# A change to a kernel

A Trainium2 kernel in raw Bass. Each change is traced through the code before it is run; then its result is given, and at the end why.

## The inputs

From the reference program:

~~~python
kernel_name = 'mk_seq_preln_d1_jaxref_r4_71c0b6'
~~~

The reference program's inputs, by name, type and shape:

~~~text
L0_attn_X: float32 [8, 512, 256]
L0_attn_Wq: float32 [256, 1024]
L0_attn_Wk: float32 [256, 256]
L0_attn_Wv: float32 [256, 256]
L0_attn_Wo: float32 [1024, 256]
L0_ffn_ln1_g: float32 [256]
L0_ffn_ln1_b: float32 [256]
L0_ffn_w1: float32 [1024, 256]
L0_ffn_b1: float32 [1024]
L0_ffn_ln2_g: float32 [1024]
L0_ffn_ln2_b: float32 [1024]
L0_ffn_w2: float32 [256, 1024]
L0_ffn_b2: float32 [256]
~~~

## The kernel

This version passes the check below. Parts that the changes do not touch are left out, as marked.

~~~python
from contextlib import ExitStack
import concourse.bass as bass
from concourse import mybir
P = 128
F32 = mybir.dt.float32
F32R = mybir.dt.float32r
BF16 = mybir.dt.bfloat16
ALU = mybir.AluOpType
ACT = mybir.ActivationFunctionType
AX_X = mybir.AxisListType.X
WINDOW = 64
SINK = 4
HD = 64
LN_EPS = 1e-5
MASKED = -1.0e30
TINY = 1.1754943508222875e-38
BIG = 3.0e38
def layer_kernel(nc, X, Wq, Wk, Wv, Wo, ln1_g, ln1_b, w1, b1, ln2_g, ln2_b, w2, b2, out):
    B, T, D = X.shape
    NH = Wq.shape[1] // HD
    NKV = Wk.shape[1] // HD
    REP = NH // NKV
    HID = w1.shape[0]
    NQ = T // P
    KD = D // P
    KF = HID // P
    KO = NH * HD // P
# ... lines 28 to 35 stand in the diff
    assert T % P == 0 and REP == 4 and NQ == 4 and KD == 2 and P == 2 * WINDOW
    x_tiles = X.rearrange("b (n p) d -> p (b n) d", p=P)
    out_tiles = out.rearrange("b (n p) d -> p (b n) d", p=P)
    ctx = ExitStack()
    with ctx:
        def sb(name, shape, dt=F32, scope=ctx):
            return scope.enter_context(nc.sbuf_tensor(name, shape, dt))
        def sem(name):
            return ctx.enter_context(nc.semaphore(name))
        x_all = sb("x_all", [P, B * NQ, D])
        wq_hi, wq_lo = (sb(f"wq_{s}", [P, KD, NH * HD], F32R) for s in ("hi", "lo"))
        wk_hi, wk_lo = (sb(f"wk_{s}", [P, KD, NKV * HD], F32R) for s in ("hi", "lo"))
        wv_hi, wv_lo = (sb(f"wv_{s}", [P, KD, NKV * HD], F32R) for s in ("hi", "lo"))
        wo_hi, wo_lo = (sb(f"wo_{s}", [P, KO, D], F32R) for s in ("hi", "lo"))
        t1T = sb("t1T", [P, KD, HID], F32R)
        t2T = sb("t2T", [P, KF, D], F32R)
        x_stats = sb("x_stats", [P, B * NQ, 6])
        lnb1 = sb("lnb1", [P, KD])
        lnb2 = sb("lnb2", [P, KF])
        mask_first = sb("mask_first", [P, P])
        mask_rest = sb("mask_rest", [P, KEYS])
        ident = sb("ident", [P, P])
# ... lines 58 to 67 left out
        with setup:
            st_wq = sb("st_wq", [P, KD, NH * HD], scope=setup)
            st_wk = sb("st_wk", [P, KD, NKV * HD], scope=setup)
            st_wv = sb("st_wv", [P, KD, NKV * HD], scope=setup)
            st_wo = sb("st_wo", [P, KO, D], scope=setup)
            st_w1 = sb("st_w1", [P, KF, D], scope=setup)
            st_w2 = sb("st_w2", [P, KD, HID], scope=setup)
# ... lines 75 to 82 left out
            tern = sb("tern", [P, 2, KF * D], BF16, scope=setup)
        attn = ExitStack()
        with attn:
            stats = sb("stats", [P, NQ, 6], scope=attn)
# ... lines 87 to 104 stand in the diff
        ffn = ExitStack()
        with ffn:
            bias1 = sb("bias1", [P, HID], scope=ffn)
            bias2 = sb("bias2", [P, D], scope=ffn)
# ... lines 109 to 119 left out
            fx_hi, fx_lo = (sb(f"fx_{s}", [P, 2, D], F32R, ffn) for s in ("hi", "lo"))
# ... lines 121 to 126 left out
            ht_hi, ht_lo = (sb(f"ht_{s}", [P, HID], F32R, ffn) for s in ("hi", "lo"))
        psum = ExitStack()
        with psum:
            ps_score = [psum.enter_context(nc.psum_tensor(f"ps_score{i}", [P, 512], F32)) for i in range(2)]
# ... lines 131 to 137 stand in the diff
            ps_th = [psum_ffn.enter_context(nc.psum_tensor(f"ps_th{i}", [P, 512], F32)) for i in range(2)]
            ps_tx = psum_ffn.enter_context(nc.psum_tensor("ps_tx", [P, 512], F32))
            ps_o = psum_ffn.enter_context(nc.psum_tensor("ps_o", [P, 512], F32))
        x_loaded = sem("x_loaded")
# ... lines 142 to 151 left out
        tT_ready = sem("tT_ready")
# ... lines 153 to 156 left out
        rstd_ready = sem("rstd_ready")
        xn_ready = sem("xn_ready")
        job_mm = sem("job_mm")
        job_hi = sem("job_hi")
# ... lines 161 to 176 stand in the diff
        fbias_mm = sem("fbias_mm")
        f_chain = sem("f_chain")
        f_pow_in = sem("f_pow_in")
        f_pow_out = sem("f_pow_out")
# ... lines 181 to 193 left out
        scale2_ready = sem("scale2_ready")
        th_mm = sem("th_mm")
        th_hi = sem("th_hi")
        th_free = sem("th_free")
# ... lines 198 to 208 stand in the diff
        NEXT_JOBS = sum(j[2] == 1 for j in ORDER)
        NEXT_HIS = sum(j[2] == 1 for j in HI_ORDER)
        assert JOBS % 2 == 0 and KO == 2 * NKV and NQ == NKV == 4
        PRE, FIRST, MID, LAST, DRAIN = range(5)
        ON = {-1: (MID, LAST, DRAIN), 0: (FIRST, MID, LAST), 1: (PRE, FIRST, MID)}
        def has(phase, rel):
            return phase in ON[rel]
        def at(b, per_batch, offset):
            return b[0] * per_batch + (b[1] * per_batch + offset)
        def jobs_of(phase, s):
            return [j for j in JOBS_AT.get(s, []) if has(phase, j[2])]
        def job_offset(phase, job):
            n = [j for j in ORDER if has(phase, j[2])].index(job)
            return n + (JOBS if phase == PRE else NEXT_JOBS if phase == FIRST else
                        NEXT_JOBS - 4 if phase in (MID, LAST) else -4)
        def hi_offset(phase, job):
            n = [j for j in HI_ORDER if has(phase, j[2])].index(job)
            return n + (HIS if phase == PRE else NEXT_HIS)
        def job_done(phase, b, kind, i):
            job = [j for j in ORDER if j[:2] == (kind, i)][0]
            if job[2] == 1:
                before = {FIRST: PRE, MID: MID, LAST: MID}[phase]
                return at(b, JOBS, job_offset(before, job) - JOBS + 3)
            return at(b, JOBS, job_offset(phase, job) + 3)
        PAIRS = 2 * UNITS
        HALOS = UNITS - NKV
        ALL_JOBS = B * JOBS
# ... lines 236 to 254 left out
        block = ctx.enter_context(nc.Block())
        @block.sync
        def _(sp):
            sp.dma_start(st_w1[:, :, :], w1.rearrange("(n p) d -> p n d", p=P)).then_inc(w_loaded[1], 16)
            sp.dma_start(st_w2[:, :, :], w2.rearrange("(n p) h -> p n h", p=P)).then_inc(w_loaded[2], 16)
            with nc.allow_non_contiguous_dma(reason="per-partition vectors of the layer norms"):
                sp.dma_start(lnb1[:, :], ln1_b.rearrange("(k p) -> p k", p=P)).then_inc(w_loaded[3], 16)
                sp.dma_start(lnb2[:, :], ln2_b.rearrange("(k p) -> p k", p=P)).then_inc(w_loaded[3], 16)
            with sp.Fori(0, B) as b:
                sp.wait_ge(x_loaded, b * 16 + 16)
                sp.dma_start(x_all[:, bass.ds(b * NQ, NQ), :], x_tiles[:, bass.ds(b * NQ, NQ), :])\
# ... lines 266 to 279 stand in the diff
                sp.dma_start(dst[:, :], src.partition_broadcast(P)).then_inc(ffn_loaded, 16)
            with sp.Fori(0, B) as c:
                for j in range(4):
                    sp.wait_ge(o_free, c * 4 + (1 + j + 1))
                    sp.dma_start(out_tiles[:, bass.ds(c * 4 + j, 1), :], f_out[:, j:j + 1, :])\
                      .then_inc(stored[j], 16)
            for j in range(4):
                sp.wait_ge(stored[j], 16 + 16 * B)
        @block.gpsimd
        def _(pool):
            def pool_gate():
                pool.tensor_tensor(gate[:, 0:1], ones[:, 0:1], ones[:, 0:1], ALU.mult)
            n = [0]
            def link(ins):
                n[0] += 1
                ins.then_inc(pool_consts, 1)
# ... lines 296 to 298 left out
            for m in (ident, ident_bf):
# ... lines 300 to 302 left out
            for m in (mask_first, mask_rest):
# ... lines 304 to 306 left out
                lo = SINK if m is mask_first else 0
                link(pool.affine_select(out=m[:, lo:P], in_=m[:, lo:P], compare_op=ALU.is_ge, fill=MASKED,
                                        base=lo + WINDOW - 1, pattern=[[1, P - lo]], channel_multiplier=-1))
            link(pool.affine_select(out=mask_rest[:, P:P + WINDOW], in_=mask_rest[:, P:P + WINDOW],
                                    compare_op=ALU.is_ge, fill=MASKED, base=-1, pattern=[[1, WINDOW]],
# ... lines 312 to 344 stand in the diff
            pool.wait_ge(f_pow_in, 2)
            pool.tensor_tensor(f_r2[:, :], f_var2[:, :], neg_half[:, :], ALU.pow).then_inc(f_pow_out, 1)
            pool.wait_ge(f_chain, 6)
            def step(n, k):
                t = k - 1
                if active(n, t):
# ... lines 351 to 354 left out
                    pool.tensor_tensor(hid[:, t % 4, :], hid[:, t % 4, :], gain2[:, :], ALU.mult).then_inc(hn_ready, 1)
                    pool.tensor_tensor(f_xb[:, t % 4:t % 4 + 1, :], x_all[:, bass.ds(n * 4 + t, 1), :],
                                       bias2[:, :].unsqueeze(1), ALU.add).then_inc(xb_ready, 1)
            tile_loop(pool, step)
        @block.scalar
        def _(act):
            for dst, src in ((st_wq, Wq), (st_wk, Wk), (st_wv, Wv), (st_wo, Wo)):
                act.dma_start(dst[:, :, :], src.rearrange("(k p) n -> p k n", p=P)).then_inc(w_loaded[0], 16)
# ... lines 363 to 367 left out
            for hi, src in ((wq_hi, st_wq), (wk_hi, st_wk), (wv_hi, st_wv), (wo_hi, st_wo)):
                act.activation(hi[:, :, :], src[:, :, :], ACT.Copy).then_inc(hi_ready, 1)
            act.wait_ge(setup_done, 1)
            def hi_part(phase, b, job):
                kind, i, _ = job
                offset = job_offset(phase, job)
# ... lines 374 to 386 stand in the diff
                act.wait_ge(rec_ready, at(b, UNITS, u + 1))
                act.wait_ge(pt_mm, at(b, UNITS, u + 1))
                for j in range(REP):
                    last = act.activation(probs[:, u % 4, j, 0:w], scores[:, u % 2, j, 0:w], ACT.Exp,
                                          bias=neg_max[:, u % 2, j:j + 1], scale=-1.0,
                                          accum_out=row_sum[:, u % 2, j:j + 1])
                last.then_inc(exp_done, 1)
            def copy_pt(b, u):
                act.wait_ge(pt_mm, at(b, UNITS, 4 + u + 1))
                act.wait_ge(y_mm, at(b, UNITS, u + 1))
# ... lines 397 to 420 stand in the diff
            batch_ring(act, body)
            act.wait_ge(job_free, 2 + ALL_JOBS)
            def step(n, k):
                t = k - 3
                if active(n, t):
                    for h in range(2):
                        act.wait_ge(th_mm, n * 8 + (2 * t + h + 1))
                        act.activation(ht_hi[:, 512 * h:512 * h + 512], ps_th[h][:, :], ACT.Copy).then_inc(th_hi, 1)
                t = k + 1
                if active(n, t):
                    act.wait_ge(tx_mm, n * 4 + (t + 1))
                    act.activation(fx_hi[:, t % 2, :], ps_tx[:, 0:D], ACT.Copy).then_inc(tx_hi, 1)
# ... lines 433 to 440 left out
                                   bias=h_negmean[:, t % 4:t % 4 + 1]).then_inc(centred, 1)
            tile_loop(act, step)
        @block.vector
# ... lines 444 to 451 stand in the diff
            steps = [0]
            def link(ins):
                steps[0] += 1
                ins.then_inc(dve_step, 1)
# ... lines 456 to 464 left out
            dve.tensor_scalar(tot_diag[:, :], ident[0:2, 0:2], tot[:, 0:1], None, ALU.mult).then_inc(sums_ready, 1)
            dve.wait_ge(total_ready, 2)
            link(dve.tensor_scalar(wmean[:, :], ps_job[0][:, 0:2], 1.0 / (HID * D), 1e-5, ALU.mult, ALU.max))
            link(dve.reciprocal(wscale[:, :], wmean[:, :]))
            link(dve.reciprocal(winv[:, :], wscale[:, :]))
            link(dve.tensor_tensor(wscale_sq[:, :], wscale[:, :], wscale[:, :], ALU.mult))
            for i, st in enumerate((st_w1, st_w2)):
                flat = st[:, :, :].rearrange("p n d -> p (n d)")
                link(dve.tensor_scalar(pos[:, :], flat, wscale[:, i:i + 1], 0.5, ALU.mult, ALU.is_gt))
                link(dve.tensor_scalar(neg[:, :], flat, wscale[:, i:i + 1], -0.5, ALU.mult, ALU.is_lt))
                dve.tensor_tensor(tern[:, i, :], pos[:, :], neg[:, :], ALU.subtract).then_inc(tern_ready, 1)
                dve.wait_ge(tern_ready, i + 1)
            for i, (lo, hi, src) in enumerate(((wq_lo, wq_hi, st_wq), (wk_lo, wk_hi, st_wk),
                                               (wv_lo, wv_hi, st_wv), (wo_lo, wo_hi, st_wo))):
                dve.wait_ge(hi_ready, i + 1)
                dve.tensor_tensor(lo[:, :, :], src[:, :, :], hi[:, :, :].bitcast(F32), ALU.subtract)
            for i, dst in enumerate((t1T[:, 0, :], t1T[:, 1, :],
# ... lines 482 to 488 stand in the diff
                kind, i, _ = job
                offset = job_offset(phase, job)
                ps = ps_job[offset % 2]
                if job in HI_ORDER:
                    dve.wait_ge(job_hi, at(b, HIS, hi_offset(phase, job) + 1))
# ... lines 494 to 515 stand in the diff
                ins.then_inc(job_free, 1)
            def result_stats(phase, b, qb):
                dve.wait_ge(job_free, at(b, JOBS, job_offset(phase, ("O", NQ + qb, -1)) + 3))
                row = x_all[:, bass.ds(at(b, NQ, qb - NQ), 1), :].rearrange("p o d -> p (o d)")
                dve.bn_stats(x_stats[:, bass.ds(at(b, NQ, qb - NQ), 1), :].rearrange("p o s -> p (o s)"), row)
            def mask_and_max(b, u, pair):
                w = KEYS if u % NQ else P
                mask = mask_rest if u % NQ else mask_first
                if pair == 0:
                    dve.wait_ge(exp_done, at(b, UNITS, u + 1))
                dve.wait_ge(score_mm, at(b, PAIRS, 2 * u + pair + 1))
                dve_gate(1 + (2 * u + pair) % 4)
                for j in (pair, pair + 2):
                    last = dve.tensor_tensor_reduce(
                        scores[:, u % 2, j, 0:w], ps_score[pair][:, (j // 2) * 256:(j // 2) * 256 + w],
                        mask[:, 0:w], -1.0, BIG, ALU.add, ALU.min, neg_max[:, u % 2, j:j + 1])
# ... lines 532 to 555 stand in the diff
                for n in range(NQ):
                    row = x_all[:, bass.ds(at(b, NQ, NQ + n), 1), :].rearrange("p o d -> p (o d)")
                    last = dve.bn_stats(stats[:, n, :], row)
# ... lines 559 to 566 left out
            def normalise(b):
                dve.wait_ge(rstd_ready, at(b, 1, 2))
                for n in range(NQ):
                    row = x_all[:, bass.ds(at(b, NQ, NQ + n), 1), :].rearrange("p o d -> p (o d)")
                    last = dve.tensor_scalar(xn[:, n, :], row, moments[:, n, 0:1], rstd[:, n:n + 1],
                                             ALU.subtract, ALU.mult)
# ... lines 573 to 587 stand in the diff
                    for job in jobs_of(phase, s):
                        lo_part(phase, b, job)
                    if has(phase, 1) and s == LN_STEP:
                        token_stats(b)
                    if has(phase, 1) and s == XN_STEP:
                        normalise(b)
            batch_ring(dve, body)
            dve.wait_ge(job_free, 2 + ALL_JOBS)
            links = [0]
            def step_link(ins):
                links[0] += 1
                ins.then_inc(f_chain, 1)
# ... lines 600 to 606 left out
            step_link(dve.tensor_tensor(f_var2[:, :], f_moments[:, :, 1], f_r1[:, :], ALU.mult))
            step_link(dve.tensor_tensor(f_var2[:, :], f_var2[:, :], f_r1[:, :], ALU.mult))
            dve.tensor_scalar(f_var2[:, :], f_var2[:, :], LN_EPS, None, ALU.add).then_inc(f_pow_in, 1)
            dve.wait_ge(f_pow_out, 2)
            step_link(dve.tensor_tensor(scale1[:, :], f_r1[:, :], f_r2[:, :], ALU.mult))
            dve.tensor_scalar(scale1[:, :], scale1[:, :], winv[:, 0:1], None, ALU.mult)
            dve.wait_ge(ffn_loaded, 64)
            dve.wait_ge(fbias_mm, 1)
            dve.scalar_tensor_tensor(out=bias1[:, :], in0=ps_z[0][:, :], scalar=winv[:, 0:1], in1=bias1[:, :],
                                     op0=ALU.mult, op1=ALU.add)
            step_link(dve.scalar_tensor_tensor(out=bias2[:, :], in0=ps_o[:, 0:D], scalar=winv[:, 1:2],
                                               in1=bias2[:, :], op0=ALU.mult, op1=ALU.add))
            assert links[0] == 6
            def step(n, k):
# ... lines 621 to 628 left out
                if active(n, t):
                    dve.wait_ge(tx_hi, n * 4 + (t + 1))
                    dve.tensor_tensor(fx_lo[:, t % 2, :], ps_tx[:, 0:D], fx_hi[:, t % 2, :].bitcast(F32),
                                      ALU.subtract).then_inc(tx_free, 1)
# ... lines 633 to 638 left out
                if active(n, t):
                    dve.wait_ge(z_mm, n * 4 + (t + 1))
                    dve.scalar_tensor_tensor(out=hid[:, t % 4, :], in0=ps_z[t % 2][:, :],
                                             scalar=scale1[:, bass.ds(n * 4 + t, 1)], in1=bias1[:, :],
                                             op0=ALU.mult, op1=ALU.add).then_inc(z_free, 1)
                t = k - 1
                if active(n, t):
# ... lines 646 to 650 left out
                    dve.tensor_scalar(h_negmean[:, t % 4:t % 4 + 1], h_moments[:, t % 4, 0:1], -1.0, None,
                                      ALU.mult).then_inc(mean_ready, 1)
                    dve.tensor_scalar(h_var[:, t % 4:t % 4 + 1], h_moments[:, t % 4, 1:2], LN_EPS,
                                      wscale_sq[:, 1:2], ALU.add, ALU.mult).then_inc(var_done, 1)
                t = k - 3
                if active(n, t):
# ... lines 657 to 660 left out
                    dve.scalar_tensor_tensor(out=f_out[:, t % 4, :], in0=ps_o[:, 0:D],
                                             scalar=scale2[:, t % 4:t % 4 + 1], in1=f_xb[:, t % 4, :],
                                             op0=ALU.mult, op1=ALU.add).then_inc(o_free, 1)
                t = k + 2
                if active(n, t):
                    row = x_all[:, bass.ds(n * 4 + t, 1), :].rearrange("p o d -> p (o d)")
                    dve.scalar_tensor_tensor(out=f_xm[:, t % 2, :], in0=row,
                                             scalar=f_moments[:, bass.ds(n * 4 + t, 1), 0:1].rearrange("p o d -> p (o d)"),
                                             in1=gain1[:, :], op0=ALU.subtract, op1=ALU.mult).then_inc(xm_ready, 1)
            tile_loop(dve, step)
        @block.tensor
        def _(pe):
            pe.wait_ge(masks_ready, 1)
            pe.wait_ge(sums_ready, 1)
            pe.transpose(ps_job[0][0:2, 0:P], wsum[:, :], ident[:, :]).then_inc(total_ready, 1)
# ... lines 676 to 682 stand in the diff
                        src = tern[:, 0, n * D + i * P:n * D + (i + 1) * P]
                    else:
                        k, d = (i - 2) * (KF // 2) + n // 2, n % 2
                        src = tern[:, 1, d * HID + k * P:d * HID + (k + 1) * P]
                    last = pe.transpose(bank[:, n * P:(n + 1) * P], src, ident_bf[:, :])
                last.then_inc(tern_T, 1)
            pe.wait_ge(setup_done, 1)
            def split_matmul(dst, terms):
                n = len(terms)
                for i, (s_hi, s_lo, m_hi, m_lo) in enumerate(terms):
                    pe.matmul(dst, s_hi, m_hi, start=(i == 0), stop=False)
                    pe.matmul(dst, s_hi, m_lo, start=False, stop=False)
                    last = pe.matmul(dst, s_lo, m_hi, start=False, stop=(i == n - 1))
                return last
            def scores_of(phase, b, u, pair):
                g, qb = divmod(u, NQ)
                w = KEYS if qb else P
                pe.wait_ge(score_free, at(b, PAIRS, 2 * u + pair + 1))
# ... lines 701 to 719 stand in the diff
                for j in range(REP):
                    last = pe.transpose(ps_pt_own[:, j * P:(j + 1) * P], probs[:, u % 4, j, 0:P], ident[:, :])
                if u % NQ:
                    for j in range(REP):
                        last = pe.transpose(ps_pt_halo[0:HALO, j * P:(j + 1) * P], probs[:, u % 4, j, P:KEYS],
                                            ident[:, :])
                last.then_inc(pt_mm, 1)
            def outputs_of(phase, b, u):
                g, qb = divmod(u % UNITS, NQ)
# ... lines 729 to 743 stand in the diff
                ps = ps_job[offset % 2]
                pe.wait_ge(job_free, at(b, JOBS, offset + 1))
                if kind == "X":
                    pe.wait_ge(xn_ready, at(b, 1, 2))
                    for n in range(NQ):
# ... lines 749 to 775 stand in the diff
            def body(phase, b):
                for s in range(UNITS):
                    if has(phase, 0):
                        scores_of(phase, b, s, 0)
                        scores_of(phase, b, s, 1)
                    if has(phase, 0 if s >= 2 else -1):
# ... lines 782 to 787 stand in the diff
            pe.wait_ge(w_loaded[3], 32)
            pe.wait_ge(job_free, 2 + ALL_JOBS)
            for h in range(2):
                for k in range(KD):
                    pe.matmul(ps_z[0][:, 512 * h:512 * h + 512], lnb1[:, k:k + 1].to_broadcast([P, P]),
                              t1T[:, k, 512 * h:512 * h + 512].bitcast(F32), start=(k == 0), stop=(k == KD - 1))
            for k in range(KF):
                last = pe.matmul(ps_o[:, 0:D], lnb2[:, k:k + 1].to_broadcast([P, P]),
# ... lines 796 to 798 left out
            def ternary_matmul(dst, terms):
                n = len(terms)
                for i, (a_hi, a_lo, w) in enumerate(terms):
                    pe.matmul(dst, a_hi, w, start=(i == 0), stop=False)
                    last = pe.matmul(dst, a_lo, w, start=False, stop=(i == n - 1))
                return last
            def step(n, k):
                t = k - 3
                if active(n, t):
                    pe.wait_ge(hn_ready, n * 4 + (t + 1))
                    for h in range(2):
                        pe.wait_ge(th_free, n * 8 + (2 * t + h + 1))
                        for i in range(4):
                            c = 4 * h + i
                            last = pe.transpose(ps_th[h][:, i * P:(i + 1) * P], hid[:, t % 4, c * P:(c + 1) * P],
                                                ident[:, :])
                        last.then_inc(th_mm, 1)
                t = k + 1
                if active(n, t):
                    pe.wait_ge(xm_ready, n * 4 + (t + 1))
                    pe.wait_ge(tx_free, n * 4 + (t + 1))
                    for i in range(KD):
                        last = pe.transpose(ps_tx[:, i * P:(i + 1) * P], f_xm[:, t % 2, i * P:(i + 1) * P],
                                            ident[:, :])
# ... lines 823 to 859 left out
~~~

## The check

Each version is built for the chip and then run in the instruction-level simulator with its race detector on. The run must end, and the outputs must be finite and agree with the reference within bounds. A version can fail by a data race, a semaphore race, a deadlock, NaN or inf, wrong values, a read of memory that it has not written, or a refusal by the build. The simulator fills memory that was never written with NaN and refuses most reads of bytes that still belong to an earlier tile.

## Change 1, to the kernel above

~~~diff
--- before.py
+++ after.py
@@ -28,8 +28,6 @@
     KM = NKV * HD // P
     HALO = WINDOW + SINK
     KEYS = P + HALO
-    EXT = NQ * KEYS
-    HALF = EXT // 2
     UNITS = NQ * NKV
     NT = B * NQ
     SCALE = 1.0 / HD ** 0.5
@@ -87,18 +85,18 @@
             moments = sb("moments", [P, NQ, 2], scope=attn)
             var_eps = sb("var_eps", [P, NQ], scope=attn)
             rstd = sb("rstd", [P, NQ], scope=attn)
-            xt_hi, xt_lo = (sb(f"xt_{s}", [P, KD, NQ, KEYS], F32R, attn) for s in ("hi", "lo"))
-            q_hi, q_lo = (sb(f"q_{s}", [P, 2, 2, T], F32R, attn) for s in ("hi", "lo"))
-            k_hi, k_lo = (sb(f"k_{s}", [P, KM, EXT], F32R, attn) for s in ("hi", "lo"))
-            ks_hi, ks_lo = (sb(f"ks_{s}", [P, KM, EXT], F32R, attn) for s in ("hi", "lo"))
-            v_own = sb("v_own", [P, NQ, NKV, 2, HD], scope=attn)
-            v_halo = sb("v_halo", [HALO, NQ - 1, NKV, 2, HD], scope=attn)
+            xt_hi, xt_lo = (sb(f"xt_{s}", [P, KD, T], F32R, attn) for s in ("hi", "lo"))
+            qq = sb("qq", [P, 2, REP, T], F32R, attn)
+            kk_hi, kk_lo = (sb(f"kk_{s}", [P, NKV, NQ, KEYS], F32R, attn) for s in ("hi", "lo"))
+            v_own = sb("v_own", [P, NQ, NKV * HD], scope=attn)
+            v_halo = sb("v_halo", [HALO, NQ - 1, NKV * HD], scope=attn)
             scores = sb("scores", [P, 2, REP, KEYS], scope=attn)
             xn = sb("xn", [P, NQ, D], scope=attn)
             probs = sb("probs", [P, 4, REP, KEYS], scope=attn)
             neg_max = sb("neg_max", [P, 2, REP], scope=attn)
             row_sum = sb("row_sum", [P, 2, REP], scope=attn)
-            row_rec = sb("row_rec", [P, 2, REP], scope=attn)
+            row_rec = sb("row_rec", [P, 4, REP], scope=attn)
+            yn = sb("yn", [P, 2, REP * HD], scope=attn)
             pt_own = sb("pt_own", [P, 2, REP * P], scope=attn)
             pt_halo = sb("pt_halo", [HALO, 2, REP * P], scope=attn)
             y_hi, y_lo = (sb(f"y_{s}", [P, NQ, KO // 2, P], F32R, attn) for s in ("hi", "lo"))
@@ -131,7 +129,8 @@
             ps_job = [psum.enter_context(nc.psum_tensor(f"ps_job{i}", [P, 512], F32)) for i in range(2)]
             ps_pt_own = psum.enter_context(nc.psum_tensor("ps_pt_own", [P, 512], F32))
             ps_pt_halo = psum.enter_context(nc.psum_tensor("ps_pt_halo", [P, 512], F32))
-            ps_y = [psum.enter_context(nc.psum_tensor(f"ps_y{i}", [P, 512], F32)) for i in range(2)]
+            ps_y = psum.enter_context(nc.psum_tensor("ps_y", [P, 512], F32))
+            ps_yt = psum.enter_context(nc.psum_tensor("ps_yt", [P, 512], F32))
         psum_ffn = ExitStack()
         with psum_ffn:
             ps_z = [psum_ffn.enter_context(nc.psum_tensor(f"ps_z{i}", [P, 1024], F32)) for i in range(2)]
@@ -161,16 +160,18 @@
         job_free = sem("job_free")
         ext_ready = sem("ext_ready")
         k_swapped = sem("k_swapped")
+        v_moved = [sem(f"v_moved{i}") for i in range(1, NQ)]
         score_mm = sem("score_mm")
         score_free = sem("score_free")
         exp_done = sem("exp_done")
         rec_chain = sem("rec_chain")
         rec_ready = sem("rec_ready")
-        probs_ready = sem("probs_ready")
         pt_mm = sem("pt_mm")
         pt_own_done = sem("pt_own_done")
         pt_halo_done = sem("pt_halo_done")
         y_mm = sem("y_mm")
+        yn_ready = sem("yn_ready")
+        yt_mm = sem("yt_mm")
         y_hi_done = sem("y_hi_done")
         y_free = sem("y_free")
         ffn_loaded = sem("ffn_loaded")
@@ -198,11 +199,13 @@
         o_mm = sem("o_mm")
         o_free = sem("o_free")
         stored = [sem(f"stored{i}") for i in range(4)]
-        JOBS_AT = {0: [("V", 1, 0), ("Q", 2, 0)], 1: [("O", 4, -1), ("V", 2, 0)], 2: [("O", 5, -1), ("Q", 3, 0)],
-                   3: [("O", 6, -1), ("V", 3, 0)], 4: [("O", 7, -1), ("K", 2, 0)], 5: [("K", 3, 0), ("Q", 4, 0)],
-                   6: [("Q", 5, 0)], 7: [("Q", 6, 0)], 8: [("Q", 7, 0)], 9: [("X", 0, 1), ("X", 1, 1), ("O", 0, 0)],
-                   10: [("O", 1, 0)], 11: [("O", 2, 0), ("K", 0, 1)], 12: [("O", 3, 0), ("K", 1, 1)], 13: [("Q", 0, 1)], 14: [("Q", 1, 1)], 15: [("V", 0, 1)]}
-        LN_STEP, POW_STEP, XN_STEP, HALO_STEP = 5, 5, 7, 8
+        JOBS_AT = {0: [("V", 1, 0), ("Q", 2, 0)], 1: [("V", 2, 0), ("Q", 3, 0)], 2: [("O", 4, -1), ("V", 3, 0)],
+                   3: [("O", 5, -1)], 4: [("O", 6, -1), ("K", 1, 0)], 5: [("O", 7, -1), ("Q", 4, 0)],
+                   6: [("Q", 5, 0)], 7: [("Q", 6, 0)], 8: [("Q", 7, 0)], 9: [("X", 0, 1), ("X", 1, 1)],
+                   10: [("O", 0, 0), ("K", 0, 1)], 11: [("O", 1, 0)], 12: [("O", 2, 0), ("Q", 0, 1)],
+                   13: [("O", 3, 0), ("Q", 1, 1)], 15: [("V", 0, 1)]}
+        LN_STEP, POW_STEP, XN_STEP = 5, 6, 7
+        HALO_STEPS = {5: ("K", 1, 0), 11: ("K", 0, 1)}
         ORDER = [j for s in range(UNITS) for j in JOBS_AT.get(s, [])]
         HI_ORDER = [j for j in ORDER if j[0] in "QXK"]
         JOBS, HIS = len(ORDER), len(HI_ORDER)
@@ -266,14 +269,22 @@
                   .then_inc(x_loaded, 16)
             def swap_keys(count, m):
                 sp.wait_ge(job_free, count)
-                for src, dst in ((k_hi, ks_hi), (k_lo, ks_lo)):
-                    sp.dma_start(dst[0:HD, m, :].bitcast(F32), src[HD:P, m, :].bitcast(F32)).then_inc(k_swapped, 16)
-                    sp.dma_start(dst[HD:P, m, :].bitcast(F32), src[0:HD, m, :].bitcast(F32)).then_inc(k_swapped, 16)
+                lower, upper = slice(0, HD), slice(HD, P)
+                for kk in (kk_hi, kk_lo):
+                    for g, src, dst in ((2 * m, lower, upper), (2 * m + 1, upper, lower)):
+                        sp.dma_start(kk[dst, g, :, 0:P].bitcast(F32), kk[src, g, :, 0:P].bitcast(F32))\
+                          .then_inc(k_swapped, 16)
+            def move_values(count, i):
+                sp.wait_ge(job_free, count)
+                sp.dma_start(v_halo[0:WINDOW, i - 1, :], v_own[P - WINDOW:P, i - 1, :]).then_inc(v_moved[i - 1], 16)
+                sp.dma_start(v_halo[WINDOW:HALO, i - 1, :], v_own[0:SINK, 0, :]).then_inc(v_moved[i - 1], 16)
             def body(phase, b):
                 for s in range(UNITS):
                     for job in jobs_of(phase, s):
-                        if job[0] == "K" and job[1] % 2:
-                            swap_keys(at(b, JOBS, job_offset(phase, job) + 3), job[1] // 2)
+                        if job[0] == "K":
+                            swap_keys(at(b, JOBS, job_offset(phase, job) + 3), job[1])
+                        if job[0] == "V" and job[1]:
+                            move_values(at(b, JOBS, job_offset(phase, job) + 3), job[1])
             batch_ring(sp, body)
             sp.wait_ge(job_free, 2 + ALL_JOBS)
             for dst, src in ((bias1, b1), (bias2, b2), (gain1, ln1_g), (gain2, ln2_g)):
@@ -312,33 +323,27 @@
                                     channel_multiplier=-1))
             pool.memset(gate[:, 31:32], 0.0).then_inc(masks_ready, 1)
             pool.wait_ge(setup_done, 1)
-            for xt in (xt_hi, xt_lo):
-                for k in range(KD):
-                    pool.memset(xt[:, k, 0, P:KEYS].bitcast(F32), 0.0)
+            for kk in (kk_hi, kk_lo):
+                pool.memset(kk[:, :, 0, P:KEYS].bitcast(F32), 0.0)
             def power(b):
                 pool.wait_ge(var_ready, at(b, 1, 2))
                 pool.tensor_tensor(rstd[:, :], var_eps[:, :], neg_half[:, 0:NQ], ALU.pow).then_inc(rstd_ready, 1)
-            def halo_columns(count):
-                pool.wait_ge(job_free, count)
+            def halo_columns(count, m):
+                pool.wait_ge(k_swapped, count)
                 pool_gate()
-                for k in range(KD):
-                    for xt in (xt_hi, xt_lo):
-                        pool.tensor_copy(xt[:, k, 1:NQ, P:P + WINDOW], xt[:, k, 0:NQ - 1, WINDOW:P])
-                        last = pool.tensor_copy(xt[:, k, 1:NQ, P + WINDOW:KEYS],
-                                                xt[:, k, 0:1, 0:SINK].to_broadcast([P, NQ - 1, SINK]))
+                pair = slice(2 * m, 2 * m + 2)
+                for kk in (kk_hi, kk_lo):
+                    pool.tensor_copy(kk[:, pair, 1:NQ, P:P + WINDOW], kk[:, pair, 0:NQ - 1, WINDOW:P])
+                    last = pool.tensor_copy(kk[:, pair, 1:NQ, P + WINDOW:KEYS],
+                                            kk[:, pair, 0:1, 0:SINK].to_broadcast([P, 2, NQ - 1, SINK]))
                 last.then_inc(ext_ready, 1)
             def body(phase, b):
                 for s in range(UNITS):
-                    if has(phase, 0):
-                        w = KEYS if s % NQ else P
-                        pool.wait_ge(rec_ready, at(b, UNITS, 2 + s + 1))
-                        pool.tensor_tensor(probs[:, s % 4, :, 0:w], probs[:, s % 4, :, 0:w],
-                                           row_rec[:, s % 2, :].unsqueeze(2).to_broadcast([P, REP, w]), ALU.mult)\
-                            .then_inc(probs_ready, 1)
+                    if s in HALO_STEPS and has(phase, HALO_STEPS[s][2]):
+                        m = HALO_STEPS[s][1]
+                        halo_columns(at(b, 64 * KM, 64 * KM if m else 64 * KM + 64), m)
                     if has(phase, 1) and s == POW_STEP:
                         power(b)
-                    if has(phase, 1) and s == HALO_STEP:
-                        halo_columns(at(b, JOBS, job_offset(phase, ("X", KD - 1, 1)) + 3))
             batch_ring(pool, body)
             pool.wait_ge(f_pow_in, 1)
             pool.tensor_tensor(f_r1[:, :], f_var[:, :], neg_half[:, :], ALU.pow).then_inc(f_pow_out, 1)
@@ -374,13 +379,17 @@
                 ps = ps_job[offset % 2]
                 act.wait_ge(job_mm, at(b, JOBS, offset + 1))
                 if kind == "X":
-                    act.activation(xt_hi[:, i, :, 0:P], ps[:, :].rearrange("p (n t) -> p n t", n=NQ), ACT.Copy)\
-                       .then_inc(job_hi, 1)
-                elif kind == "K":
-                    m, h = divmod(i, 2)
-                    act.activation(k_hi[:, m, h * HALF:(h + 1) * HALF], ps[:, 0:HALF], ACT.Copy).then_inc(job_hi, 1)
-                elif kind == "Q":
-                    act.activation(q_hi[:, i // 2 % 2, i % 2, :], ps[:, :], ACT.Copy, scale=SCALE).then_inc(job_hi, 1)
+                    act.activation(xt_hi[:, i, :], ps[:, :], ACT.Copy).then_inc(job_hi, 1)
+                    return
+                for half in range(2):
+                    rows = slice(half * HD, (half + 1) * HD)
+                    if kind == "K":
+                        last = act.activation(kk_hi[rows, 2 * i + half, :, 0:P],
+                                              ps[rows, :].rearrange("p (n t) -> p n t", n=NQ), ACT.Copy)
+                    else:
+                        last = act.activation(qq[rows, i // 2 % 2, i % 2 * 2 + half, :], ps[rows, :], ACT.Copy,
+                                              scale=SCALE)
+                last.then_inc(job_hi, 1)
             def exps(b, u):
                 w = KEYS if u % NQ else P
                 act.wait_ge(score_free, at(b, PAIRS, 2 + 2 * u + 2))
@@ -397,24 +406,21 @@
                 act.activation(pt_own[:, u % 2, :], ps_pt_own[:, :], ACT.Copy).then_inc(pt_own_done, 1)
             def y_hi_part(phase, b, u):
                 g, qb = divmod(u % UNITS, NQ)
-                act.wait_ge(y_mm, at(b, UNITS, 2 + u + 1))
+                act.wait_ge(yt_mm, at(b, UNITS, 2 + u + 1))
                 if 0 <= u < NQ and has(phase, -1):
                     act.wait_ge(job_mm, at(b, JOBS, job_offset(phase, ("O", NQ + qb, -1)) + 1))
                 elif u >= 0 and g == 2:
                     act.wait_ge(job_mm, at(b, JOBS, job_offset(phase, ("O", qb, 0)) + 1))
-                for half in range(2):
-                    rows = slice(half * HD, (half + 1) * HD)
-                    src = ps_y[u % 2][rows, :].rearrange("p (m h q) -> p m h q", m=2, h=2)[:, :, half, :]
-                    last = act.activation(y_hi[rows, qb, g % 2 * 2:g % 2 * 2 + 2, :], src, ACT.Copy)
-                last.then_inc(y_hi_done, 1)
+                act.activation(y_hi[:, qb, g % 2 * 2:g % 2 * 2 + 2, :],
+                               ps_yt[:, 0:2 * P].rearrange("p (k t) -> p k t", k=2), ACT.Copy).then_inc(y_hi_done, 1)
             def body(phase, b):
                 for s in range(UNITS):
                     if has(phase, 0):
                         exps(b, s)
                     if has(phase, 0 if s >= 2 else -1):
                         copy_pt(b, s - 2)
-                    if has(phase, 0 if s >= 3 else -1):
-                        y_hi_part(phase, b, s - 3)
+                    if has(phase, 0 if s >= 4 else -1):
+                        y_hi_part(phase, b, s - 4)
                     for job in jobs_of(phase, s):
                         if job in HI_ORDER:
                             hi_part(phase, b, job)
@@ -444,8 +450,8 @@
         def _(dve):
             def dve_gate(i=0):
                 dve.memset(gate[:, 1 + i:2 + i], 0.0)
-            for i, (s, n) in enumerate(((job_free, 2), (score_free, 2), (exp_done, 2), (rec_ready, 2), (probs_ready, 2),
-                         (pt_mm, 4), (pt_own_done, 1), (pt_halo_done, 1), (y_mm, 2), (y_free, 2),
+            for i, (s, n) in enumerate(((job_free, 2), (score_free, 2), (exp_done, 2), (rec_ready, 2), (yn_ready, 4), (yt_mm, 2),
+                         (pt_mm, 4), (pt_own_done, 1), (pt_halo_done, 1), (y_mm, 2), (y_free, 1),
                          (tx_free, 1), (th_free, 2), (z_free, 2), (o_free, 1), (x_loaded, 16),
                          *((x, 16) for x in stored))):
                 dve.memset(gate[:, 8 + i:9 + i], 0.0).then_inc(s, n)
@@ -482,7 +488,7 @@
                                      t2T[:, 0:KF // 2, :].rearrange("p k d -> p (k d)"),
                                      t2T[:, KF // 2:KF, :].rearrange("p k d -> p (k d)"))):
                 dve.wait_ge(tern_T, i + 1)
-                dve.tensor_copy(dst, (ps_score + ps_y)[i][:, :].bitcast(BF16)).then_inc(tT_ready, 1)
+                dve.tensor_copy(dst, (*ps_score, ps_y, ps_yt)[i][:, :].bitcast(BF16)).then_inc(tT_ready, 1)
             dve.memset(gate[:, 7:8], 0.0).then_inc(setup_done, 1)
             dve.wait_ge(setup_done, 1)
             def lo_part(phase, b, job):
@@ -494,22 +500,21 @@
                 else:
                     dve.wait_ge(job_mm, at(b, JOBS, offset + 1))
                 if kind == "X":
-                    ins = dve.tensor_tensor(xt_lo[:, i, :, 0:P], ps[:, :].rearrange("p (n t) -> p n t", n=NQ),
-                                            xt_hi[:, i, :, 0:P].bitcast(F32), ALU.subtract)
-                elif kind == "K":
-                    m, h = divmod(i, 2)
-                    cols = slice(h * HALF, (h + 1) * HALF)
-                    ins = dve.tensor_tensor(k_lo[:, m, cols], ps[:, 0:HALF], k_hi[:, m, cols].bitcast(F32),
-                                            ALU.subtract)
-                elif kind == "Q":
-                    ins = dve.scalar_tensor_tensor(out=q_lo[:, i // 2 % 2, i % 2, :], in0=ps[:, :], scalar=SCALE,
-                                                   in1=q_hi[:, i // 2 % 2, i % 2, :].bitcast(F32), op0=ALU.mult, op1=ALU.subtract)
+                    ins = dve.tensor_tensor(xt_lo[:, i, :], ps[:, :], xt_hi[:, i, :].bitcast(F32), ALU.subtract)
+                elif kind in "KQ":
+                    for half in range(2):
+                        rows, other = slice(half * HD, (half + 1) * HD), slice((1 - half) * HD, (2 - half) * HD)
+                        if kind == "K":
+                            ins = dve.tensor_tensor(kk_lo[rows, 2 * i + half, :, 0:P],
+                                                    ps[rows, :].rearrange("p (n t) -> p n t", n=NQ),
+                                                    kk_hi[rows, 2 * i + half, :, 0:P].bitcast(F32), ALU.subtract)
+                        else:
+                            slot, j = i // 2 % 2, i % 2 * 2 + half
+                            ins = dve.scalar_tensor_tensor(out=qq[other, slot, j, :], in0=ps[rows, :], scalar=SCALE,
+                                                           in1=qq[rows, slot, j, :].bitcast(F32),
+                                                           op0=ALU.mult, op1=ALU.subtract)
                 elif kind == "V":
-                    own = ps[:, 0:NKV * HD].rearrange("p (g o d) -> p g o d", g=NKV, o=1)
-                    ins = dve.tensor_copy(v_own[:, i, :, :, :], own.to_broadcast([P, NKV, 2, HD]))
-                    if i:
-                        halo = ps[0:HALO, 256:256 + NKV * HD].rearrange("p (g o d) -> p g o d", g=NKV, o=1)
-                        ins = dve.tensor_copy(v_halo[:, i - 1, :, :, :], halo.to_broadcast([HALO, NKV, 2, HD]))
+                    ins = dve.tensor_copy(v_own[:, i, :], ps[:, 0:NKV * HD])
                 else:
                     row = x_all[:, bass.ds(at(b, NQ, i if i < NQ else i - 2 * NQ), 1), :].rearrange("p o d -> p (o d)")
                     ins = dve.tensor_tensor(row, row, ps[:, 0:D], ALU.add)
@@ -532,24 +537,29 @@
                 last.then_inc(score_free, 1)
             def reciprocals(b, u):
                 dve.wait_ge(exp_done, at(b, UNITS, 2 + u + 1))
-                dve.wait_ge(probs_ready, at(b, UNITS, u + 1))
-                dve.tensor_scalar(row_rec[:, u % 2, :], row_sum[:, u % 2, :], TINY, None, ALU.max)\
+                dve.wait_ge(yn_ready, at(b, UNITS, u + 1))
+                dve.tensor_scalar(row_rec[:, u % 4, :], row_sum[:, u % 2, :], TINY, None, ALU.max)\
                     .then_inc(rec_chain, 1)
                 dve.wait_ge(rec_chain, at(b, UNITS, u + 1))
-                dve.reciprocal(row_rec[:, u % 2, :], row_rec[:, u % 2, :]).then_inc(rec_ready, 1)
+                dve.reciprocal(row_rec[:, u % 4, :], row_rec[:, u % 4, :]).then_inc(rec_ready, 1)
             def copy_pt(b, u):
                 dve.wait_ge(pt_mm, at(b, UNITS, 4 + u + 1))
                 dve.wait_ge(y_mm, at(b, UNITS, u + 1))
                 dve.tensor_copy(pt_halo[:, u % 2, :], ps_pt_halo[0:HALO, :]).then_inc(pt_halo_done, 1)
+            def normalise_outputs(b, u):
+                dve.wait_ge(y_mm, at(b, UNITS, 2 + u + 1))
+                dve.wait_ge(rec_ready, at(b, UNITS, 2 + u + 1))
+                dve.wait_ge(yt_mm, at(b, UNITS, u + 1))
+                dve.tensor_tensor(yn[:, u % 2, :].rearrange("p (j d) -> p j d", j=REP),
+                                   ps_y[:, 0:REP * HD].rearrange("p (j d) -> p j d", j=REP),
+                                   row_rec[:, u % 4, :].unsqueeze(2).to_broadcast([P, REP, HD]), ALU.mult)\
+                    .then_inc(yn_ready, 1)
             def y_lo_part(b, u):
                 g, qb = divmod(u % UNITS, NQ)
                 dve.wait_ge(y_hi_done, at(b, UNITS, u + 1))
-                for half in range(2):
-                    rows = slice(half * HD, (half + 1) * HD)
-                    src = ps_y[u % 2][rows, :].rearrange("p (m h q) -> p m h q", m=2, h=2)[:, :, half, :]
-                    last = dve.tensor_tensor(y_lo[rows, qb, g % 2 * 2:g % 2 * 2 + 2, :], src,
-                                             y_hi[rows, qb, g % 2 * 2:g % 2 * 2 + 2, :].bitcast(F32), ALU.subtract)
-                last.then_inc(y_free, 1)
+                dve.tensor_tensor(y_lo[:, qb, g % 2 * 2:g % 2 * 2 + 2, :],
+                                  ps_yt[:, 0:2 * P].rearrange("p (k t) -> p k t", k=2),
+                                  y_hi[:, qb, g % 2 * 2:g % 2 * 2 + 2, :].bitcast(F32), ALU.subtract).then_inc(y_free, 1)
             CHAIN = 2
             def token_stats(b):
                 dve.wait_ge(x_loaded, at(b, 16, 48))
@@ -573,15 +583,17 @@
                 last.then_inc(xn_ready, 1)
             def body(phase, b):
                 for s in range(UNITS):
+                    if has(phase, 0 if s >= 4 else -1):
+                        normalise_outputs(b, s - 4)
                     if has(phase, 0 if s >= 1 else -1):
                         reciprocals(b, s - 1)
                     if has(phase, 0):
                         mask_and_max(b, s, 0)
                         mask_and_max(b, s, 1)
+                    if has(phase, 0 if s >= 5 else -1):
+                        y_lo_part(b, s - 5)
                     if (s - 2) % NQ and has(phase, 0 if s >= 2 else -1):
                         copy_pt(b, s - 2)
-                    if has(phase, 0 if s >= 4 else -1):
-                        y_lo_part(b, s - 4)
                     for kind, i, _ in jobs_of(phase, s - 1):
                         if kind == "O" and i >= NQ:
                             result_stats(phase, b, i - NQ)
@@ -676,7 +688,7 @@
             pe.wait_ge(sums_ready, 2)
             pe.matmul(ps_job[0][:, 0:2], ones[0:2, :], tot_diag[:, :], start=True, stop=True).then_inc(total_ready, 1)
             for i in range(4):
-                bank = (ps_score + ps_y)[i][:, :].bitcast(BF16)
+                bank = (*ps_score, ps_y, ps_yt)[i][:, :].bitcast(BF16)
                 pe.wait_ge(tern_ready, i // 2 + 1)
                 for n in range(KF):
                     if i < 2:
@@ -701,19 +713,15 @@
                 if pair == 0 and qb == 0:
                     pe.wait_ge(job_free, job_done(phase, b, "Q", 2 * g + 1))
                     if g % 2 == 0:
-                        pe.wait_ge(k_swapped, at(b, 64 * KM, 64 * (g // 2 + 1)))
-                half = pair
+                        pe.wait_ge(ext_ready, at(b, KM, g // 2 + 1))
                 for j in (pair, pair + 2):
-                    rows = slice(half * HD, (half + 1) * HD)
-                    kh, kl = (k_hi, k_lo) if g % 2 == half else (ks_hi, ks_lo)
-                    last = split_matmul(ps_score[pair][:, (j // 2) * 256:(j // 2) * 256 + w],
-                                        [(q_hi[rows, g % 2, j // 2, qb * P:(qb + 1) * P],
-                                          q_lo[rows, g % 2, j // 2, qb * P:(qb + 1) * P],
-                                          kh[rows, g // 2, qb * KEYS:qb * KEYS + w],
-                                          kl[rows, g // 2, qb * KEYS:qb * KEYS + w])])
+                    dst = ps_score[pair][:, (j // 2) * 256:(j // 2) * 256 + w]
+                    q = qq[:, g % 2, j, qb * P:(qb + 1) * P]
+                    pe.matmul(dst, q, kk_hi[:, g, qb, 0:w], start=True, stop=False)
+                    last = pe.matmul(dst, q, kk_lo[:, g, qb, 0:w], start=False, stop=True)
                 last.then_inc(score_mm, 1)
             def transpose_probs(b, u):
-                pe.wait_ge(probs_ready, at(b, UNITS, 2 + u + 1))
+                pe.wait_ge(exp_done, at(b, UNITS, 2 + u + 1))
                 pe.wait_ge(pt_own_done, at(b, UNITS, u + 1))
                 if u % NQ:
                     pe.wait_ge(pt_halo_done, at(b, HALOS, halos_before(u) + 1))
@@ -729,15 +737,25 @@
                 pe.wait_ge(pt_own_done, at(b, UNITS, 1 + u + 1))
                 if qb:
                     pe.wait_ge(pt_halo_done, at(b, HALOS, 1 + halos_before(u) + 1))
-                pe.wait_ge(y_free, at(b, UNITS, u + 1))
+                pe.wait_ge(yn_ready, at(b, UNITS, 4 + u))
                 if 0 <= u < NQ:
                     pe.wait_ge(job_free, job_done(phase, b, "V", qb))
-                v = v_own[:, qb, g, :, :].rearrange("p t d -> p (t d)")
-                last = pe.matmul(ps_y[u % 2][:, :], v, pt_own[:, u % 2, :], start=True, stop=(qb == 0))
-                if qb:
-                    v = v_halo[:, qb - 1, g, :, :].rearrange("p t d -> p (t d)")
-                    last = pe.matmul(ps_y[u % 2][:, :], v, pt_halo[:, u % 2, :], start=False, stop=True)
+                    if qb:
+                        pe.wait_ge(v_moved[qb - 1], at(b, 32, 32))
+                for j in range(REP):
+                    dst, cols = ps_y[:, j * HD:(j + 1) * HD], slice(g * HD, (g + 1) * HD)
+                    last = pe.matmul(dst, pt_own[:, u % 2, j * P:(j + 1) * P], v_own[:, qb, cols],
+                                     start=True, stop=(qb == 0))
+                    if qb:
+                        last = pe.matmul(dst, pt_halo[:, u % 2, j * P:(j + 1) * P], v_halo[:, qb - 1, cols],
+                                         start=False, stop=True)
                 last.then_inc(y_mm, 1)
+            def transpose_outputs(b, u):
+                pe.wait_ge(yn_ready, at(b, UNITS, 4 + u + 1))
+                pe.wait_ge(y_free, at(b, UNITS, u + 1))
+                for k in range(2):
+                    last = pe.transpose(ps_yt[:, k * P:(k + 1) * P], yn[:, u % 2, k * P:(k + 1) * P], ident[:, :])
+                last.then_inc(yt_mm, 1)
             def job_product(phase, b, job):
                 kind, i, _ = job
                 offset = job_offset(phase, job)
@@ -749,27 +767,21 @@
                         last = pe.transpose(ps[:, n * P:(n + 1) * P], xn[:, n, i * P:(i + 1) * P], ident[:, :])
                 elif kind == "K":
                     if i == 0:
-                        pe.wait_ge(ext_ready, at(b, 1, 2))
-                    m, h = divmod(i, 2)
-                    cols = slice(h * (NQ // 2), (h + 1) * (NQ // 2))
-                    last = split_matmul(ps[:, 0:HALF],
-                                        [(wk_hi[:, k, m * P:(m + 1) * P], wk_lo[:, k, m * P:(m + 1) * P],
-                                          xt_hi[:, k, cols, :], xt_lo[:, k, cols, :]) for k in range(KD)])
+                        pe.wait_ge(job_free, at(b, JOBS, job_offset(phase, ("X", KD - 1, 1)) + 3))
+                    last = split_matmul(ps[:, :],
+                                        [(wk_hi[:, k, i * P:(i + 1) * P], wk_lo[:, k, i * P:(i + 1) * P],
+                                          xt_hi[:, k, :], xt_lo[:, k, :]) for k in range(KD)])
                 elif kind == "V":
                     last = split_matmul(ps[:, 0:256],
-                                        [(xt_hi[:, k, i, 0:P], xt_lo[:, k, i, 0:P], wv_hi[:, k, :], wv_lo[:, k, :])
-                                         for k in range(KD)])
-                    if i:
-                        last = split_matmul(ps[0:HALO, 256:512],
-                                            [(xt_hi[:, k, i, P:KEYS], xt_lo[:, k, i, P:KEYS],
-                                              wv_hi[:, k, :], wv_lo[:, k, :]) for k in range(KD)])
+                                        [(xt_hi[:, k, i * P:(i + 1) * P], xt_lo[:, k, i * P:(i + 1) * P],
+                                          wv_hi[:, k, :], wv_lo[:, k, :]) for k in range(KD)])
                 elif kind == "Q":
                     last = split_matmul(ps[:, :],
                                         [(wq_hi[:, k, i * P:(i + 1) * P], wq_lo[:, k, i * P:(i + 1) * P],
-                                          xt_hi[:, k, :, 0:P], xt_lo[:, k, :, 0:P]) for k in range(KD)])
+                                          xt_hi[:, k, :], xt_lo[:, k, :]) for k in range(KD)])
                 else:
                     half, qb = divmod(i, NQ)
-                    pe.wait_ge(y_free, at(b, UNITS, 2 + (qb - NQ if half else qb + NQ) + 1))
+                    pe.wait_ge(y_free, at(b, UNITS, 1 + (qb - NQ if half else qb + NQ) + 1))
                     last = split_matmul(ps[:, 0:D], [(y_hi[:, qb, k, :], y_lo[:, qb, k, :], wo_hi[:, half * KO // 2 + k, :],
                                                       wo_lo[:, half * KO // 2 + k, :]) for k in range(KO // 2)])
                 last.then_inc(job_mm, 1)
@@ -782,6 +794,8 @@
                         transpose_probs(b, s - 2)
                     if has(phase, 0 if s >= 3 else -1):
                         outputs_of(phase, b, s - 3)
+                    if has(phase, 0 if s >= 4 else -1):
+                        transpose_outputs(b, s - 4)
                     for job in jobs_of(phase, s):
                         job_product(phase, b, job)
             batch_ring(pe, body)
~~~

### Trace

1. The hunks in order:
   - Constants: EXT and HALF are removed.
   - SBUF: xt becomes [P,KD,T]. q_hi/q_lo become qq. k/ks become kk with NQ×KEYS. v_own/v_halo lose their duplicate. row_rec gets 4 slots and yn is new.
   - PSUM: ps_y[2] becomes ps_y and ps_yt.
   - Semaphores: v_moved[3], yn_ready and yt_mm are added, and probs_ready is removed.
   - Schedule: JOBS_AT changes, POW_STEP becomes 6, and HALO_STEPS is new.
   - SP: key duplication inside kk, and value moves.
   - Pool: halo columns are built on kk, and the probability multiply is gone.
   - ACT: hi parts by row half, and y_hi from ps_yt.
   - DVE: initial counts, lo parts, reciprocals, normalise_outputs and y_lo.
   - PE: two-matmul scores, outputs with queries on partitions, transpose_outputs, and the job operands.

2. Space. xt falls from 12544 to 8192 B, qq stays at 16384, and kk stays at 25088. v_own falls from 8192 to 4096 and v_halo from 6144 to 3072. yn adds 2048 and row_rec 32, so the total shrinks. PSUM stays at eight banks. The gate memsets now reach column 8+19=27, below Pool's column 31. Gate's allocation and any other use of column 27 are left out.

3. Job arithmetic. Per batch there are V4, Q8, K2, X2 and O8, which is 24 and even. The rel=1 jobs are X0, X1, K0, Q0, Q1 and V0, so NEXT_JOBS=6. FIRST starts at 6. MID starts at 24b+6−4, because four O jobs are still owed. DRAIN starts at −4 relative to 24B. All three agree with the jobs actually issued before them.

4. Scores mathematics. Head j=i%2*2+half has its hi part in `qq[rows,...]` and its lo part in `qq[other,...]`. kk holds the same 64 key rows in both halves: g=2m goes lower to upper and g=2m+1 upper to lower. One 128-row contraction with kk_hi gives (q_hi+q_lo)·k_hi, and the second adds kk_lo. The product is complete. The DVE instruction reads rows 0:64 of PSUM and SBUF and writes 64:128. Is that legal? The inputs share a start, only one is in PSUM, and the output start is tracked separately in the Trainium skill's VectorE account of held instructions. The two-SBUF-inputs hang condition does not arise.

5. Overwriting qq. Q4 and Q5 (slot 0) issue at steps 5 and 6, after units 0–3. Q6 issues at step 7 after `scores_of` for unit 7, the last slot-1 reader of group 1. Q0 and Q1 come at 12 and 13, after unit 11. Q2 and Q3 come at 0 and 1 of the next batch, after unit 15. ACT writes only after job_mm, and the TensorE page of the Trainium skill states that MATMULs complete in program order.

6. kk chain. Each K job issues four DMAs, 64 counts. K0 of batch b+1 is awaited at 128b+192 and K1 of batch b at 128b+128. In PRE with b=−1 the first is 64, which is right. Can K1's DMAs fill K0's count? K1's matmul at step 4 follows unit 0's `pe.wait_ge(ext_ready, ...)` at 2b+1, which needs all 64 of K0. The next K0 at step 10 follows unit 8's wait at 2b+2. The counts cannot mix. The same waits put Pool and DMA reads before the next ACT or DVE write. Group 0/1 is rewritten from step 10, after unit 7; group 2/3 from step 4, before unit 8. Tile 0's halo columns are not read, since w=P there.

7. Values. V1 is produced at step 0 after `outputs_of(-3)`, which is old unit 13, the last reader of tile 1. V2 follows unit 14, V3 follows unit 15, and V0 at step 15 follows unit 12. move_values(i) waits for V_i's job_free, which also covers V_{i−1} and V0. Two DMAs give 32, awaited in full by `pe.wait_ge(v_moved[qb - 1], at(b, 32, 32))`. Those waits occur in units 1–3, before any later V job can overwrite the DMA sources or release another increment. Rows 0:64 are the previous window and 64:68 the sink, matching kk's column order. Every row read has a writer.

8. Softmax without the Pool multiply. What replaces probs_ready? `exp_done` at 2+u+1 orders the transpose after the exponentials. probs reuse is held by pt_mm at u+1, meaning unit u−4. row_sum reuse is held by rec_ready, unit u−2. row_rec[u%4] is rewritten after yn_ready at u+1, again unit u−4 with initial count 4. All the removed waits have successors.

9. ps_y, yn and ps_yt.
   - `pe.wait_ge(yn_ready, at(b, UNITS, 4 + u))` means unit u−1 has been read out of ps_y, so PE and DVE do not meet in that bank.
   - yn[u%2] is rewritten after yt_mm at u+1, unit u−2.
   - ps_yt is written after y_free at u+1, unit u−1 with initial 1. ACT reads first, then DVE after y_hi_done.
   - Four head groups use start=True in one bank. Each finishes before the next clears the bits, and data remains, as the PSUM page of the Trainium skill describes.

10. Layout and y buffers. Transposing columns k*128 of yn gives heads 2k and 2k+1 at slot g%2*2+k. The wo chunk half*4+slot equals 2g+k. O0 at step 10 waits for y_free 1+4+1, unit 4. y_hi of unit 8 at ACT step 12 waits for O0's job_mm. O4 at step 2 waits for old unit 12, whose y_lo runs at DVE step 1. New unit 0's y_hi at step 4 waits for O4.

11. Deadlock, middle trip s=8. DVE normalise(4) needs PE outputs(4) in step 7. That needs pt_own_done of 4 (ACT step 6), pt_halo_done where qb is nonzero, and yn_ready of 3 (DVE step 7, first item). PE transpose_outputs(3) needs y_lo(2), DVE step 7 after mask(7), which needs scores(7) from the start of PE step 7. y_lo(3) in DVE step 8 needs ACT step 7, whose copy_pt(5) needs PE transpose_probs(5) in step 7. Every dependency points backwards. Pool at step 5 needs only K1 (step 4), then power at 6 serves DVE at 7. K0 waits for X1's job_free, from DVE step 9. No cycle appears.

12. Phase ends and FFN. FIRST skips s<4 for normalisation and transposes on both engines. DRAIN runs exactly those trips, and y_lo for s<5. O7 at step 5 waits for unit 15's y_lo. The final job_free wait therefore covers all accesses to ps_y, ps_yt and the attention buffers before FFN storage aliases them. Ternary banks use the same four-element tuple on PE and DVE.

13. Forecast. No fault follows from the printed lines. The riskiest new access is the v_halo DMA write beside old-batch readers. It is closed by `sp.wait_ge(job_free, count)`, since V_i's matmul follows the last reader on PE. Residual doubt lies in the partition-shifted DVE write and the left-out lines. The version is expected to pass.

Verdict before the run: it passes the check (chance of passing: 86 in 100).

### Result

The version passed the check.

## Why change 1 passed

A near version failed with a data race:

~~~text
RaceCondition: Single-core race (core 0)
READ(xt_hi) without proper synchronization with prior op WRITE(xt_hi) which is Activation instruction #12, but this READ is only synchronized with Activation instructions through #11.
Prior Instruction I-463 : ACT Activation wait:S[job_mm]>=2 out=[dt.float32r@xt_hi_set+512:[[1024, 128], [1, 512]]] in=[dt.float32@ps_job1_set:[[512, 128], [1, 512]], 0, 1, 0] func=ActivationFunctionType.Copy  update:S[job_hi]++1
[cut]
~~~

From that version to this one (the hunks that bear on the fault; 5 others are left out):

~~~diff
--- before.py
+++ after.py
@@ -767,4 +767,6 @@
                         last = pe.transpose(ps[:, n * P:(n + 1) * P], xn[:, n, i * P:(i + 1) * P], ident[:, :])
                 elif kind == "K":
+                    if i == 0:
+                        pe.wait_ge(job_free, at(b, JOBS, job_offset(phase, ("X", KD - 1, 1)) + 3))
                     last = split_matmul(ps[:, :],
                                         [(wk_hi[:, k, i * P:(i + 1) * P], wk_lo[:, k, i * P:(i + 1) * P],
~~~

The easiest place to break is K0, the first product that reads both halves of `xt_hi`. The bank wait `pe.wait_ge(job_free, at(b, JOBS, offset + 1))` only proves that the job two places earlier is done. In PRE the O jobs are absent, so the order is X0, X1, K0. K0's offset then comes to 2 and the wait is `job_free` >= 3: the initial 2 plus X0. X1 needs 4.

The version that passed adds, for `i == 0`, a wait on `("X", KD - 1, 1)` with `+ 3`. In PRE that gives 1 + 3 = 4. DVE raises that count after its own X1 write, which waits for `job_hi`, so both `xt_hi` and `xt_lo` are ordered.

The near version lacked this line. Its message names the write at `xt_hi_set+512`, which is X1's half, with `wait:S[job_mm]>=2`, which is PRE's X1. Its "only synchronized with Activation instructions through #11" fits an order that ends at X0. The reader is cut from the message; it is likely K0's matmul.

In FIRST and MID, O0 stands between X1 and K0, so the bank wait already reaches X1 and the added line matters only in PRE. The deciding rule, that a read needs a wait covering the write, comes from the message; the counts come from the code.

The trace in hindsight. The forecast was right. Steps 6 to 10 carry most of the pass, and their recounted waits hold. The real risk is met only in step 11, "K0 waits for X1's job_free", which is used there against deadlock. No step asks whether K0's read of xt is ordered after X1's write, or notices that PRE's bank wait stops at 3. Step 13 names the v_halo DMA as the riskiest access; its closing line holds, but the near run broke at xt.

The result settles for the build and simulator the partition-shifted DVE write doubted in steps 4 and 13, and the gate columns of step 2, whose allocation is left out. It settles nothing about the chip.

To carry over. When a stage between a producer and its consumer is moved away and its wait goes too, recount the remaining bank-reuse wait in every phase, above all the prologue where skipped jobs bring the two closer together.
